# A change to a kernel

A Trainium2 kernel in raw Bass. Each change is traced through the code before it is run; then its result is given, and at the end why.

## The inputs

From the reference program:

~~~python
kernel_name = 'mk_decoder_postln_d1_seqx_r2_098e56'
~~~

The reference program's inputs, by name, type and shape:

~~~text
x: float32 [4, 1024, 512]
ctx_1024: float32 [4, 1024, 512]
mask_BxSxS2_ik1: int32 [4, 1024, 1024]
L0_attn_Wa: float32 [512, 16]
L0_attn_ba: float32 [16]
L0_attn_We: float32 [512, 16]
L0_attn_be: float32 [16]
L0_attn_Wi: float32 [512, 512]
L0_attn_Wo: float32 [512, 512]
L0_attn_Wv: float32 [512, 512]
L0_attn_Wout: float32 [512, 512]
L0_attn_chi: float32 [16]
L0_attn_beta_p: float32 [16]
L0_attn_iv_p: float32 [16]
L0_attn_ov_p: float32 [16]
L0_xattn_Wq: float32 [512, 512]
L0_xattn_bq: float32 [512]
L0_xattn_Wk: float32 [512, 512]
L0_xattn_bk: float32 [512]
L0_xattn_Wv: float32 [512, 512]
L0_xattn_bv: float32 [512]
L0_xattn_Wo: float32 [512, 512]
L0_xattn_bo: float32 [512]
L0_ffn_sim_matrix: float32 [512, 16]
L0_ffn_gates: float32 [16]
L0_ffn_q_proj: float32 [16, 512, 64]
L0_ffn_k_proj: float32 [16, 512, 64]
L0_ffn_v_proj: float32 [16, 512, 64]
L0_ffn_o_proj: float32 [16, 64, 512]
~~~

## The kernel

This version passes the check below. Parts that the changes do not touch are left out, as marked.

~~~python
import math
from contextlib import ExitStack
import concourse.bass as bass
from concourse import mybir
P = 128
B, S, D, H = 4, 1024, 512, 16
DH = D // H
KT = D // P
TT = S // P
CH = 512
NC_ = S // CH
HALF = TT // NC_
PAIRS = H // 2
EPS = 1e-5
SCALE = DH ** -0.5
MASKED = -57344.0 * 16384.0
ABSENT = -1e8
STACK_DMAS = 6
SLOTS = 3
PRING = 4
ALU = mybir.AluOpType
ACT = mybir.ActivationFunctionType
AX = mybir.AxisListType
# ... lines 24 to 28 left out
SLOT = (0, 1, 2, 0, 1, 2, 1, 0)
HALF_KINDS = ("Q", "K", "EX", "AP", "V", "CS", "st", "out", "xt", "xpad")
WIDE_KINDS = ("sm", "mneg", "sel", "RZ", "wpad")
CHUNKS = {"xk": KT, "wv": 2, "wk": 2, "wq": 2, "wo": 2}
MAXIMA = ((2, 3, 3, 3, 3, 3, 2, 2),) + ((2,) * 8,) * 4 + ((2, 3, 3, 3, 3, 3, 1, 0), (2, 2, 2, 2, 1, 0, 0, 0), (0,) * 8)
DIRECT = ((0, 1, 2, 7), (3, 4, 7), (3, 7), (3, 4, 7), (3, 7), (3, 4, 7), (3, 4, 7), tuple(range(TT)))
def block_parts(masked, p, kt):
    if not masked:
        return (0, 1)
    parts = (0, 1) if kt in DIRECT[p] else (0,)
    return parts + ((2,) if kt == TT - 1 and len(DIRECT[p]) < TT else ())
def pair_steps(masked, nxt):
    units = lambda p: [("sm", p, h, t) for h in range(2) for t in range(TT)]
    ahead = [m for p in range(1, 6) for m in units(p)] + units(7)[:7] + units(6) + units(7)[7:]
    norm_at = {n: (n,) for n in range(5)} if masked else {4: (0,)}
    steps = []
# ... lines 45 to 104 left out
def section_steps(masked, att, nxt):
    steps = []
    first = [("sm", 0, h, t) for h in range(2) for t in range(TT)]
    def with_maxima(units, rates):
        out = []
        for unit, rate in zip(units, rates):
            out.extend(unit)
            out.extend(first[:rate])
            del first[:rate]
        return out
# ... lines 115 to 143 left out
                steps += [("mask", TT + t)] + ([("mload", TT + t + 2)] if t < TT - 2 else [])
            steps += tail[t]
        steps += [("load", "wk", 0), ("load", "wk", 1)]
    else:
        steps += [step for some in tail for step in some]
    if att:
        if masked:
            steps.append(("bo",))
        steps += [("ct", t) for t in range(4)]
        for t in range(TT):
            if nxt and t < 2:
                steps += [("split", "wk", t), ("load", "wq", t)]
            steps.append(("out", t))
            if t + 4 < TT:
                steps.append(("ct", t + 4))
    elif nxt:
        for k in range(2):
            steps += [("split", "wk", k), ("load", "wq", k)]
    after = [("root",), ("ln", 0), ("ln", 1)] if att else []
    if nxt:
        store = [("store",)] if att else []
# ... lines 165 to 204 left out
class Section:
    def __init__(self, number, i, att, nxt, steps):
        self.number, self.i, self.att, self.nxt, self.steps = number, i, att, nxt, steps
        one = lambda b: bass.ds(b, 1)
        if number == 0:
            self.next_batch = one(0)
        elif number == 1:
            self.batch, self.next_batch = one(i), one(i + 1)
        else:
            self.batch = one(B - 1)
class Count:
    def __init__(self, lists, test):
        self.at = [{s: n for n, s in enumerate(s for s in steps if test(s))} for steps in lists]
        self.first, self.body = len(self.at[0]), len(self.at[1])
    def before(self, sec):
        if sec.number == 0:
            return 0
        if sec.number == 1:
            return sec.i * self.body + self.first
        return self.first + (B - 1) * self.body
    def upto(self, sec, step):
        n = self.at[sec.number][step] + 1
        if sec.number == 0:
            return n
        if sec.number == 1:
            return sec.i * self.body + self.first + n
        return self.first + (B - 1) * self.body + n
class Ring:
    def __init__(self, lists, kinds, size=2):
        self.size = size
        self.count = Count(lists, lambda s: s[0] in kinds)
        assert self.count.body % size == 0
    def place(self, sec, step):
        c, size = self.count, self.size
        n = c.at[sec.number][step]
        if sec.number == 0:
            return n % size, n // size
        if sec.number == 1:
            return (c.first + n) % size, sec.i * (c.body // size) + (c.first + n) // size
        n += c.first + (B - 1) * c.body
        return n % size, n // size
def attention(nc, masked, io):
    lists = [section_steps(masked, False, True), section_steps(masked, True, True), section_steps(masked, True, False)]
# ... lines 248 to 253 left out
        def __init__(self, test):
            self.at = [{s[1:]: n for n, s in enumerate(s for s in steps if test(s))}
                       for steps in numbered]
            self.first, self.body = len(self.at[0]), len(self.at[1])
# ... lines 258 to 281 left out
    gates = kind_count("EX")
    ctx = ExitStack()
    with ctx:
# ... lines 285 to 287 left out
        ctx.enter_context(nc.sbuf_tensor(f"arena{int(masked)}", [P, size], mybir.dt.uint8))
        start = -(-base // 64) * 64
        wide = {F32: 4, F32R: 4, BF16: 2, FP8: 1, I32: 4}
        def sb(name, shape, dt=F32, at=None):
            n = wide[dt]
            for k in shape[1:]:
                n *= k
            if at is None:
                at = start + used[0]
                used[0] += -(-n // 64) * 64
                assert used[0] + 64 <= size, (name, used[0], size)
            t = nc.alloc_sbuf_tensor_at(f"{name}_{int(masked)}", shape, dt, offset=at)
            place[name] = at
            return t
        place = {}
        sem = lambda n: ctx.enter_context(nc.semaphore(f"{n}_{int(masked)}"))
# ... lines 304 to 315 left out
        first = sb("first", [P, 4, S], F32R) if masked else qk
# ... lines 317 to 320 left out
        eye = sb("eye", [P, P])
# ... lines 322 to 339 left out
            bo = sb("bo", [P, D])
# ... lines 341 to 346 left out
        else:
# ... lines 348 to 355 left out
            over_dram = nc.dram_tensor("over_aperture", [B, H, S], F32).ap()
# ... lines 357 to 362 left out
        psum = lambda n, shape: ctx.enter_context(nc.psum_tensor(f"{n}_{int(masked)}", shape, F32))
# ... lines 364 to 366 left out
        const_in = sem("const_in")
# ... lines 368 to 373 left out
        stage_full = [sem(f"stage_full{b}") for b in range(2)]
# ... lines 375 to 416 left out
        CONSTS = 6 if masked else 7
        def chunk_parts(what, k):
            if what == "xk":
                return x_hi[:, k, :], x_lo[:, k, :]
            w = wkv if what in ("wv", "wk") else w0
            half = lambda part: w[:, part, 2 * k:2 * k + 2, :].rearrange("p k n -> p (k n)")
            return half(0), half(1)
        def alone(eng):
            eng.sem_inc(apart, 1)
        def wide_unit(eng, sec, step):
            b, n = wide_ring.place(sec, step)
            eng.wait_ge(wide_full[b], n + 1)
            return wides[b], wide_free[b]
        def half_unit(eng, sec, step):
            b, n = half_ring.place(sec, step)
            eng.wait_ge(half_full[b], n + 1)
            return halfs[b], half_free[b]
        def half_emptied(eng, sec, step):
            b, n = half_ring.place(sec, step)
            eng.wait_ge(half_free[b], n + 1)
        def pair_stacked(eng, sec, p, h, earlier=False):
            s = SLOT[p]
            n = stacks[s].before(sec) if earlier else stacks[s].upto(sec, ("stack", p))
            eng.wait_ge(stacked[s][h], n * (STACK_DMAS // 2 * 16))
        def row_landed(eng, sec, p, now):
            s = SLOT[p]
            eng.wait_ge(mrow_in[s], (rows[s].upto(sec, ("mneg", p)) if now else rows[s].before(sec)) * 16)
        def stage_landed(eng, sec, what, k):
            n = loads.upto(sec, ("load", what, k))
            b = (loads.at[sec.number]["load", what, k]) % 2
            eng.wait_ge(stage_full[b], (n + 1 - b) * 8 if sec.number != 1 else
                        sec.i * (loads.body * 8) + (loads.first + loads.at[1]["load", what, k] + 2 - b) // 2 * 16)
            return stage[:, b, :]
        block = ctx.enter_context(nc.Block(f"layer{int(masked)}"))
        @block.sync
        def _(sp):
            for t, src in ((eye, io["eye"]), (neg_eye, io["neg_eye"])):
                sp.dma_start(t[:, :], src).then_inc(const_in, 16)
            if masked:
                sp.dma_start(bq[:, :], io["bq"].rearrange("(g p) -> p g", p=P),
# ... lines 457 to 596 left out
            def split(raw, hi, lo):
                pool.tensor_scalar(hi, raw, 1.0, 0.0, ALU.mult, ALU.add)
                pool.drain()
                return pool.tensor_tensor(lo, raw, hi.bitcast(F32), ALU.subtract)
# ... lines 601 to 722 left out
            def parts(out, hi_l, lo_l, hi_r, lo_r):
                for k in range(KT):
                    for n, (a, b) in enumerate(((hi_l, hi_r), (hi_l, lo_r), (lo_l, hi_r))):
                        last = pe.matmul(out, a(k), b(k), start=(k == 0 and n == 0), stop=(k == KT - 1 and n == 2))
                return last
            def ones_rounds(p):
                return [(p, kt, part) for kt in range(TT) for part in block_parts(masked, p, kt) if part > 0]
            def chunks_ready(sec, what):
                done = ("split", what, CHUNKS[what] - 1)
                if fast(sec.number, what):
                    pe.wait_ge(lo_ready, los.upto(sec, done))
                else:
                    pe.wait_ge(pool_split, pool_splits.upto(sec, done))
# ... lines 736 to 879 left out
        def _(act):
            act.wait_ge(const_in, 16 * CONSTS)
            def run(sec):
                for step in sec.steps:
# ... lines 884 to 1018 left out
                    elif kind == "xt":
# ... lines 1020 to 1022 left out
                        act.activation(xts[c][:, :, t % HALF * P:(t % HALF + 1) * P],
                                       bank[:, :].rearrange("p (k n) -> p k n", k=KT), ACT.Copy).then_inc(free, 1)
                        if t % HALF == HALF - 1:
                            act.drain().then_inc(xt_ready, 1)
# ... lines 1027 to 1046 left out
        def _(dve):
            dve.memset(acc[:, :, :], 0.0)
            dve.sem_inc(stored, 1)
            dve.wait_ge(const_in, 16 * CONSTS)
            if masked:
                dve.memset(ones[:, :], 1.0)
# ... lines 1053 to 1090 left out
            def layer_norm(tiles):
                for q in tiles:
                    dve.tensor_scalar(y[:, q, :], y[:, q, :], mv[:, q, 0:1], rstd[:, q:q + 1],
                                      ALU.subtract, ALU.mult).then_inc(x_ready, 1)
            def turn_weights(n):
                if n == 0:
# ... lines 1097 to 1125 left out
            def run(sec):
                for step in sec.steps:
                    kind = step[0]
                    if kind in ("K", "Q") and step[1] == 0:
# ... lines 1130 to 1136 left out
                        if masked:
                            dve.scalar_tensor_tensor(out=first[:, at + 1, part], in0=bank[:, :],
                                                     scalar=(bq if kind == "Q" else bk)[:, 0:1],
                                                     in1=first[:, at, part].bitcast(F32), op0=ALU.add,
                                                     op1=ALU.subtract).then_inc(free, 1)
                        else:
                            dve.tensor_tensor(first[:, at + 1, part], bank[:, :], first[:, at, part].bitcast(F32),
                                              ALU.subtract).then_inc(free, 1)
                        dve.drain().then_inc(lo_ready, 1)
                    elif kind == "xs":
# ... lines 1147 to 1164 left out
                    elif kind == "mask":
# ... lines 1166 to 1173 left out
                        dve.tensor_scalar(mask[:, t, :], mstage[:, n % 2, :], 0, fill,
                                          ALU.is_equal, ALU.mult, saturate=False).then_inc(mstage_free, 1)
                    elif kind == "V":
                        t = step[1]
# ... lines 1178 to 1186 left out
                    elif kind == "EX":
# ... lines 1188 to 1192 left out
                        if c == 0 and sec.att:
                            dve.wait_ge(over_sent, sections.before(sec) * 16)
                            alone(dve)
                        dve.wait_ge(gate_exp, gates.upto(sec, step))
                        alone(dve)
                        over = over_gate[:, c * CH:(c + 1) * CH]
# ... lines 1199 to 1297 left out
                            root(sec, 1, ("root",))
                        layer_norm(range(HALF + 2 * n, HALF + 2 * n + 2))
            run(Section(0, None, False, True, lists[0]))
            with dve.Fori(0, B - 1) as i:
                run(Section(1, i, True, True, lists[1]))
            run(Section(2, None, True, False, lists[2]))
WS, WK = 2, 2
E = 16
HD = 64
WIDE = E * HD
FK = WIDE // P
RING = 8
INV = HD ** -0.5
BANK_KINDS = ("lg", "p", "turn", "out", "score", "prob_t", "pv", "mixed_t", "pad")
def key_halves(t):
    return range(1 if t < HALF else NC_)
def token_slot(g, tile):
    two, one, now, nxt, after = (tile(n) for n in range(g - 2, g + 3))
    keys = key_halves(one[1]) if one else ()
    order = [
        ("load", after), ("split", nxt), ("square", nxt),
        ("p", now, 0), ("turn", one), ("out", two), ("p", now, 1),
        *[("score", one, c) for c in keys],
        ("norm_root", nxt), ("var_root", two), ("p", now, 2), ("ln", two), ("p", now, 3),
        *[("prob_t", one, c) for c in keys],
        ("lg", nxt), ("p", now, 4), ("pv", one), ("store", two), ("p", now, 5), ("mixed_t", one, 0), ("mixed_t", one, 1),
        ("route", nxt),
    ]
    return [step for step in order if step[1]]
def token_sections():
    opening = lambda n: (1, n) if n >= 0 else None
    inner = lambda n: (n // TT, n % TT)
    closing = lambda n: (0, n) if n < TT else None
    first = [("load", (1, 0)), ("w", 0), ("w", 1), ("load", (1, 1)), ("split", (1, 0)), ("square", (1, 0)),
             ("lg", (1, 0)), ("norm_root", (1, 0)), ("route", (1, 0))]
    for step in token_slot(0, opening) + token_slot(1, opening):
        if step[0] == "p" and step[1] == (1, 0) and step[2]:
            first += [("w", 2 * step[2]), ("w", 2 * step[2] + 1)]
        if step[0] == "p" and step[1] == (1, 1) and step[2] < 4:
            first.append(("w", 12 + step[2]))
        first.append(step)
    body = [step for g in range(2, TT + 2) for step in token_slot(g, inner)]
    body += [("pad", n) for n in range(-sum(step[0] in BANK_KINDS for step in body) % RING)]
    return first, body, [step for g in range(2, TT + 2) for step in token_slot(g, closing)]
def expert_layer(nc, io):
    lists = [list(steps) for steps in token_sections()]
    ring = Ring(lists, BANK_KINDS, RING)
    ctx = ExitStack()
    with ctx:
# ... lines 1347 to 1349 left out
        ctx.enter_context(nc.sbuf_tensor("arena_e", [P, size], mybir.dt.uint8))
        def sb(name, shape, dt=F32):
            n = 4
            for k in shape[1:]:
                n *= k
            at = start + used[0]
            used[0] += -(-n // 64) * 64
            assert used[0] + 64 <= size, (name, used[0], size)
            return nc.alloc_sbuf_tensor_at(f"{name}_e", shape, dt, offset=at)
        sem = lambda n: ctx.enter_context(nc.semaphore(f"{n}_e"))
        w_in = sb("w_in", [P, 6, 2, KT, CH], F32R)
        w_out = sb("w_out", [P, 2, FK, D], F32R)
        w_stage = sb("w_stage", [P, WS, WK, CH])
        x_raw = sb("x_raw", [P, 2, KT, P])
        x = sb("x", [P, 2, 2, KT, P], F32R)
        y = sb("y", [P, TT, D])
        weighted = sb("weighted", [P, 2, 2 * CH])
        qk = sb("qk", [P, 2, 2, HD])
        v = sb("v", [P, TT, HD])
# ... lines 1369 to 1373 left out
        mixed_t = sb("mixed_t", [P, 2, FK, P], F32R)
        eye = sb("eye", [P, P])
        causal = sb("causal", [P, P])
        lower = sb("lower", [P, E, E])
        beats = sb("beats", [P, E, E])
        sim_raw = sb("sim_raw", [P, KT, E])
        sim_sq = sb("sim_sq", [P, KT, E])
        sim = sb("sim", [P, 2, KT, E], F32R)
        ones = sb("ones", [P, P])
        norm = sb("norm", [P, 4, E])
        gates = sb("gates", [P, E])
        lg = sb("lg", [P, E])
        pick = sb("pick", [P, E])
        rw = sb("rw", [P, TT, E])
        small = sb("small", [P, 8])
        sums = sb("sums", [P, TT])
        root = sb("root", [P, TT])
        junk = sb("junk", [P, D])
        nmax = sb("nmax", [P, 2, 2])
# ... lines 1393 to 1395 left out
        mv = sb("mv", [P, TT, 2])
        sd = sb("sd", [P, TT])
        rstd = sb("rstd", [P, TT])
        tmp = sb("tmp", [P, TT])
        bank_of = [ctx.enter_context(nc.psum_tensor(f"work{b}_e", [P, CH], F32)) for b in range(RING)]
        const_in = sem("const_in")
        setup = sem("setup")
        apart = sem("apart")
        norm_sem = sem("norm_sem")
        work_full = [sem(f"work_full{b}") for b in range(RING)]
        work_free = [sem(f"work_free{b}") for b in range(RING)]
        stage_full = [sem(f"stage_full{b}") for b in range(WS)]
        stage_free = sem("stage_free")
        w_hi = sem("w_hi")
        w_ready = sem("w_ready")
        x_in = [sem(f"x_in{b}") for b in range(2)]
        y_in = [sem(f"y_in{b}") for b in range(2)]
        x_hi = sem("x_hi")
        x_ready = sem("x_ready")
        squared = sem("squared")
# ... lines 1416 to 1428 left out
        var_ready = sem("var_ready")
        rstd_ready = sem("rstd_ready")
        y_ready = sem("y_ready")
        stored = sem("stored")
        w_chunks = [w_in[:, w, :, k:k + WK, :] for w in range(6) for k in range(0, KT, WK)]
        w_chunks += [w_out[:, :, k:k + WK, :] for k in range(0, FK, WK)]
        keys = lambda t, c: min(CH, (t + 1) * P - c * CH)
        scored = lambda t: sum(len(key_halves(q)) for q in range(t))
        def token_tile(sec, tile):
            if sec.number == 0:
                return tile[1]
            if sec.number == 1:
                return sec.i * TT + (tile[0] * TT + tile[1])
            return (B - 1) * TT + tile[1]
        def score_no(sec, tile, c):
            n = scored(tile[1]) + c
            if sec.number == 0:
                return n
            if sec.number == 1:
                return sec.i * scored(TT) + (tile[0] * scored(TT) + n)
            return (B - 1) * scored(TT) + n
        def full(eng, sec, step):
            b, n = ring.place(sec, step)
            eng.wait_ge(work_full[b], n + 1)
            return bank_of[b], work_free[b]
        def alone(eng):
            eng.sem_inc(apart, 1)
        block = ctx.enter_context(nc.Block("experts"))
        @block.sync
        def _(sp):
            for t, src in ((eye, io["eye"]), (causal, io["causal"])):
                sp.dma_start(t[:, :], src).then_inc(const_in, 16)
            sp.dma_start(sim_raw[:, :, :], io["sim"].rearrange("(k p) e -> p k e", p=P)).then_inc(const_in, 16)
            sp.dma_start(gates[:, :], io["gates"].partition_broadcast(P)).then_inc(const_in, 16)
            sp.dma_start(lower[:, :, :], io["lower"].partition_broadcast(P)).then_inc(const_in, 16)
            def run(sec):
                for step in sec.steps:
                    kind = step[0]
                    if kind == "load":
                        tile = step[1]
                        t = tile[1]
                        n = token_tile(sec, tile)
                        batch = sec.next_batch if tile[0] else sec.batch
                        if sec.number or t >= 2:
                            sp.wait_ge(x_ready, n - 1)
                            alone(sp)
                        if sec.number:
                            sp.wait_ge(stored, n * 16 - (4 * 16 - 1))
                            alone(sp)
                        sp.dma_start(x_raw[:, t % 2, :, :], io["src_t"][batch, :, t * P:(t + 1) * P]
                                     .rearrange("b (k p) s -> p (b k) s", p=P)).then_inc(x_in[t % 2], 16)
                        sp.dma_start(y[:, t, :], io["res"][batch, t * P:(t + 1) * P, :]
                                     .rearrange("b p d -> (b p) d")).then_inc(y_in[t % 2], 16)
                    elif kind == "w":
                        n = step[1]
                        if n >= WS:
                            sp.wait_ge(stage_free, n - WS + 1)
                        w, k = n // (KT // WK), n % (KT // WK) * WK
                        if w < 6:
                            src = io[("wq", "wk", "wv")[w // 2]][k * P:(k + WK) * P, (w % 2) * CH:(w % 2 + 1) * CH]
                        else:
                            k = (n - 6 * KT // WK) * WK
                            src = io["wo"][k * P:(k + WK) * P, :]
                        sp.dma_start(w_stage[:, n % WS, :, :], src.rearrange("(k p) n -> p k n", p=P))\
                          .then_inc(stage_full[n % WS], 16)
                    elif kind == "store":
                        t = step[1][1]
                        sp.wait_ge(y_ready, token_tile(sec, step[1]) + 1)
                        alone(sp)
                        sp.dma_start(io["out"][sec.batch, t * P:(t + 1) * P, :].rearrange("b p d -> (b p) d"), y[:, t, :])\
                          .then_inc(stored, 16)
            run(Section(0, None, False, True, lists[0]))
            with sp.Fori(0, B - 1) as i:
                run(Section(1, i, True, True, lists[1]))
            run(Section(2, None, True, False, lists[2]))
            sp.wait_ge(stored, 1 + B * TT * 16)
        @block.gpsimd
        def _(pool):
            pool.sem_inc(stored, 1)
            def run(sec):
                for step in sec.steps:
                    kind = step[0]
                    if kind == "split":
                        b = step[1][1] % 2
                        pool.wait_ge(x_hi, token_tile(sec, step[1]) + 1)
                        alone(pool)
                        pool.tensor_tensor(x[:, b, 1, :, :], x_raw[:, b, :, :], x[:, b, 0, :, :].bitcast(F32), ALU.subtract)
                        pool.drain().then_inc(x_ready, 1)
                    elif kind == "p" and step[2] % 2:
                        _, tile, w = step
                        t = tile[1]
                        pool.wait_ge(weighted_in, token_tile(sec, tile) * 3 + (w // 2 + 1))
                        alone(pool)
                        buf = weighted[:, (3 * t + w // 2) % 2, :]
                        for n in (CH, CH // 2, CH // 4):
                            pool.tensor_tensor(buf[:, 0:n], buf[:, 0:n], buf[:, n:2 * n], ALU.add)
                            pool.drain()
                        dst = qk[:, t % 2, w // 2, :] if w < 4 else v[:, t, :]
                        pool.tensor_tensor(dst, buf[:, 0:HD], buf[:, HD:2 * HD], ALU.add)
                        pool.drain().then_inc(summed, 1)
                    elif kind == "ln":
                        t = step[1][1]
                        pool.wait_ge(rstd_ready, token_tile(sec, step[1]) + 1)
                        alone(pool)
                        pool.tensor_scalar(y[:, t, :], y[:, t, :], mv[:, t, 0:1], rstd[:, t:t + 1],
                                           ALU.subtract, ALU.mult)
                        pool.drain().then_inc(y_ready, 1)
            run(Section(0, None, False, True, lists[0]))
            with pool.Fori(0, B - 1) as i:
                run(Section(1, i, True, True, lists[1]))
            run(Section(2, None, True, False, lists[2]))
        @block.tensor
        def _(pe):
            pe.wait_ge(setup, 1)
            pe.wait_ge(norm_sem, 1)
            for k in range(KT):
                last = pe.matmul(bank_of[0][:, 0:E], ones[:, :], sim_sq[:, k, :], start=(k == 0), stop=(k == KT - 1))
            last.then_inc(norm_sem, 1)
            pe.wait_ge(norm_sem, 5)
            def parts(out, hi_l, lo_l, hi_r, lo_r, tiles=KT):
                for k in range(tiles):
                    for n, (a, b) in enumerate(((hi_l, hi_r), (hi_l, lo_r), (lo_l, hi_r))):
                        last = pe.matmul(out, a(k), b(k), start=(k == 0 and n == 0),
                                         stop=(k == tiles - 1 and n == 2))
                return last
            def run(sec):
                for step in sec.steps:
# ... lines 1556 to 1570 left out
                    elif kind == "p":
                        w = step[2]
                        if sec.number == 0 and t == 0:
                            pe.wait_ge(w_ready, (w + 1) * KT // WK)
                        last = parts(bank[:, :], lambda k: x[:, t % 2, 0, k, :], lambda k: x[:, t % 2, 1, k, :],
                                     lambda k: w_in[:, w, 0, k, :], lambda k: w_in[:, w, 1, k, :])
# ... lines 1577 to 1586 left out
                    elif kind == "prob_t":
                        c = step[2]
                        pe.wait_ge(prob_ready, score_no(sec, tile, c) + 1)
                        for j in range(keys(t, c) // P):
                            last = pe.transpose(bank[:, j * P:(j + 1) * P], prob[:, c * CH + j * P:c * CH + (j + 1) * P],
# ... lines 1592 to 1605 left out
                    elif kind == "out":
                        if sec.number == 1 and t == 0:
                            pe.wait_ge(w_ready, len(w_chunks))
                            alone(pe)
                        pe.wait_ge(lo_ready, number * 2 + 2)
# ... lines 1611 to 1620 left out
        def _(act):
# ... lines 1622 to 1625 left out
            act.drain().then_inc(norm_sem, 1)
            def run(sec):
                for step in sec.steps:
                    kind = step[0]
                    if kind == "w":
                        n = step[1]
                        act.wait_ge(stage_full[n % WS], 16 * (n // WS + 1))
                        act.activation(w_chunks[n][:, 0, :, :], w_stage[:, n % WS, :, :], ACT.Copy).then_inc(w_hi, 1)
                        continue
                    if kind == "pad":
                        bank, free = full(act, sec, step)
                        alone(act)
                        act.drain().then_inc(free, 1)
                        continue
# ... lines 1640 to 1642 left out
                    if kind == "split":
                        act.wait_ge(x_in[t % 2], (number + (2 - t % 2)) * 8)
                        alone(act)
                        if sec.number or t >= 2:
                            act.wait_ge(weighted_in, number * 3 - 3)
                            alone(act)
                        act.activation(x[:, t % 2, 0, :, :], x_raw[:, t % 2, :, :], ACT.Copy).then_inc(x_hi, 1)
                    elif kind == "square":
                        act.wait_ge(y_in[t % 2], (number + (2 - t % 2)) * 8)
                        alone(act)
                        act.activation(junk[:, :], y[:, t, :], ACT.Square, accum_out=sums[:, t:t + 1])
                        act.drain().then_inc(squared, 1)
                    elif kind == "norm_root":
                        act.wait_ge(squared, number + 1)
                        alone(act)
                        act.activation(root[:, t:t + 1], sums[:, t:t + 1], ACT.Sqrt)
# ... lines 1659 to 1669 left out
                    elif kind == "turn":
                        bank, free = full(act, sec, step)
                        alone(act)
                        act.activation(q_t[:, :], bank[0:HD, 0:P], ACT.Copy)
                        act.activation(k_t[:, t * P:(t + 1) * P], bank[0:HD, P:2 * P], ACT.Copy).then_inc(free, 1)
                        act.drain().then_inc(turned_in, 1)
                    elif kind == "score":
# ... lines 1677 to 1685 left out
                    elif kind == "prob_t":
# ... lines 1687 to 1689 left out
                        act.activation(prob_t[:, c * 4:c * 4 + keys(t, c) // P, :].rearrange("p k n -> p (k n)"),
                                       bank[:, 0:keys(t, c)], ACT.Copy).then_inc(free, 1)
                        if c == key_halves(t)[-1]:
                            act.drain().then_inc(prob_t_ready, 1)
# ... lines 1694 to 1700 left out
            with act.Fori(0, B - 1) as i:
                run(Section(1, i, True, True, lists[1]))
            run(Section(2, None, True, False, lists[2]))
        @block.vector
        def _(dve):
            dve.memset(ones[:, :], 1.0)
            dve.wait_ge(const_in, 16 * 5)
            dve.tensor_tensor(sim_sq[:, :, :], sim_raw[:, :, :], sim_raw[:, :, :], ALU.mult)
            dve.drain().then_inc(setup, 1)
            dve.engine_nop().then_inc(norm_sem, 1)
            dve.wait_ge(norm_sem, 2)
            dve.tensor_copy(norm[:, 0, :], bank_of[0][:, 0:E])
            dve.tensor_scalar(gates[:, :], gates[:, :], -87.0, None, ALU.max)
            dve.drain().then_inc(norm_sem, 1)
            dve.wait_ge(norm_sem, 4)
            def better_root(out, sq, root_, hold):
                dve.tensor_scalar(root_, root_, 1e-12, None, ALU.max)
                dve.drain()
                dve.reciprocal(hold, root_)
                dve.drain()
                dve.tensor_tensor(hold, hold, sq, ALU.mult)
                dve.drain()
                dve.tensor_tensor(hold, hold, root_, ALU.add)
                dve.drain()
                dve.tensor_scalar(out, hold, 0.5, 1e-12, ALU.mult, ALU.max)
                dve.drain()
# ... lines 1727 to 1732 left out
            dve.drain()
            dve.reciprocal(gates[:, :], norm[:, 2, :])
            dve.tensor_copy(sim[:, 0, :, :], sim_sq[:, :, :])
            dve.drain()
            dve.tensor_tensor(sim[:, 1, :, :], sim_sq[:, :, :], sim[:, 0, :, :].bitcast(F32), ALU.subtract)
            dve.drain().then_inc(norm_sem, 1)
            def route(sec, step, number, t):
                dve.wait_ge(rooted, number + 1)
                alone(dve)
                better_root(small[:, 1:2], sums[:, t:t + 1], root[:, t:t + 1], small[:, 2:3])
                dve.reciprocal(small[:, 1:2], small[:, 1:2])
                bank, free = full(dve, sec, ("lg", step[1]))
                alone(dve)
                dve.drain()
                dve.scalar_tensor_tensor(out=lg[:, :], in0=bank[:, 0:E], scalar=small[:, 1:2], in1=gates[:, :],
                                         op0=ALU.mult, op1=ALU.subtract).then_inc(free, 1)
                dve.drain()
                me = lg[:, :].unsqueeze(2).to_broadcast([P, E, E])
                other = lg[:, :].unsqueeze(1).to_broadcast([P, E, E])
                weight = rw[:, t, :]
                dve.tensor_tensor(beats[:, :, :], other, me, ALU.is_equal)
                dve.drain()
                dve.tensor_tensor(beats[:, :, :], beats[:, :, :], lower[:, :, :], ALU.mult)
                dve.drain()
                dve.tensor_reduce(weight, beats[:, :, :], AX.X, ALU.add)
                dve.drain()
                dve.tensor_tensor(beats[:, :, :], other, me, ALU.is_gt)
                dve.drain()
                dve.tensor_reduce(pick[:, :], beats[:, :, :], AX.X, ALU.add)
                dve.drain()
                dve.tensor_tensor(weight, weight, pick[:, :], ALU.add)
                dve.tensor_scalar(lg[:, :], lg[:, :], 0.0, None, ALU.max)
                dve.drain()
                dve.tensor_reduce(small[:, 3:4], lg[:, :], AX.X, ALU.max)
                dve.drain()
                dve.tensor_scalar(pick[:, :], lg[:, :], small[:, 3:4], None, ALU.subtract)
                dve.drain().then_inc(pick_in, 1)
                dve.tensor_scalar(small[:, 4:5], small[:, 3:4], 0.0, None, ALU.is_le)
                dve.tensor_scalar(lg[:, :], lg[:, :], 0.0, None, ALU.is_gt)
                dve.drain()
                dve.tensor_scalar(weight, weight, 2.0, small[:, 4:5], ALU.is_lt, ALU.mult)
                dve.drain()
                dve.tensor_tensor(weight, weight, lg[:, :], ALU.add)
                dve.wait_ge(pick_out, number + 1)
                alone(dve)
                dve.drain()
                dve.tensor_tensor(weight, weight, pick[:, :], ALU.mult)
                dve.drain()
                dve.tensor_reduce(small[:, 5:6], weight, AX.X, ALU.add)
                dve.drain()
                dve.reciprocal(small[:, 6:7], small[:, 5:6])
                dve.drain()
                dve.tensor_scalar(weight, weight, small[:, 6:7], None, ALU.mult)
                dve.drain()
            def run(sec):
                for step in sec.steps:
                    kind = step[0]
                    if kind == "w":
                        n = step[1]
                        w = w_chunks[n]
                        dve.wait_ge(w_hi, n + 1)
                        dve.tensor_tensor(w[:, 1, :, :], w_stage[:, n % WS, :, :], w[:, 0, :, :].bitcast(F32),
                                          ALU.subtract).then_inc(stage_free, 1)
                        dve.drain().then_inc(w_ready, 1)
                        continue
                    if kind == "pad":
                        continue
                    tile = step[1]
                    t = tile[1]
                    number = token_tile(sec, tile)
                    if kind == "route":
                        route(sec, step, number, t)
                    elif kind == "p":
                        w = step[2]
                        bank, free = full(dve, sec, step)
                        alone(dve)
                        if w % 2 == 0 and (sec.number or 3 * t + w // 2 >= 2):
                            dve.wait_ge(summed, number * 3 + (w // 2 - 1))
                            alone(dve)
# ... lines 1812 to 1835 left out
                    elif kind == "pv":
                        bank, free = full(dve, sec, step)
                        alone(dve)
                        last_c = key_halves(t)[-1]
                        dve.wait_ge(prob_ready, score_no(sec, tile, last_c) + 1)
                        alone(dve)
                        over = rtot[:, t % 2:t % 2 + 1]
# ... lines 1843 to 1892 left out
def constants():
    import numpy as np
    eye = np.eye(P, dtype=np.float32)
    sign = np.where(np.arange(P) % DH < DH // 2, 1.0, -1.0).astype(np.float32).reshape(P, 1)
    return {"eye": eye, "neg_eye": -eye, "sign": sign,
            "causal": np.where(np.arange(P)[None, :] > np.arange(P)[:, None], np.float32(-1e30), np.float32(0)),
            "lower": np.tril(np.ones((E, E), np.float32), -1)}
def turned(a, axes):
    import numpy as np
    return np.ascontiguousarray(np.transpose(a, axes))
def program(nc, ins, out):
    scratch = lambda name, shape: nc.dram_tensor(name, shape, F32).ap()
# ... lines 1905 to 1908 left out
        wv=ins["L0_attn_Wv"], wo=ins["L0_attn_Wout"], wo_swapped=ins["Wout_swapped"],
        wo_turned=scratch("wo_turned", [D, D]), wa=ins["L0_attn_Wa"], we=ins["L0_attn_We"], ba=ins["L0_attn_ba"],
        be=ins["L0_attn_be"], beta=ins["L0_attn_beta_p"], iv=ins["L0_attn_iv_p"], ov=ins["L0_attn_ov_p"],
# ... lines 1912 to 1919 left out
        wk=ins["k_proj_t"], wv=ins["v_proj_t"], wo=ins["o_proj"], out=out, eye=ins["eye"],
        causal=ins["causal"], lower=ins["lower"]))
def kernel(**inputs):
# ... lines 1923 to 1942 left out
    ins = {name: nc.dram_tensor(name, a.shape, mybir.dt.from_np(a.dtype), kind="ExternalInput").ap()
           for name, a in arrays.items()}
    out = nc.dram_tensor("out", (B, S, D), F32, kind="ExternalOutput").ap()
# ... lines 1946 to 1949 left out
~~~

## The check

Each version is built for the chip and then run in the instruction-level simulator with its race detector on. The run must end, and the outputs must be finite and agree with the reference within bounds. A version can fail by a data race, a semaphore race, a deadlock, NaN or inf, wrong values, a read of memory that it has not written, or a refusal by the build. The simulator fills memory that was never written with NaN and refuses most reads of bytes that still belong to an earlier tile.

## Change 1, to the kernel above

~~~diff
--- before.py
+++ after.py
@@ -147,9 +147,11 @@
     else:
         steps += [step for some in tail for step in some]
     if att:
-        if masked:
+        if masked and nxt:
             steps.append(("bo",))
         steps += [("ct", t) for t in range(4)]
+        if masked and not nxt:
+            steps.append(("bo",))
         for t in range(TT):
             if nxt and t < 2:
                 steps += [("split", "wk", t), ("load", "wq", t)]
@@ -1301,7 +1303,7 @@
             with dve.Fori(0, B - 1) as i:
                 run(Section(1, i, True, True, lists[1]))
             run(Section(2, None, True, False, lists[2]))
-WS, WK = 2, 2
+WK = 2
 E = 16
 HD = 64
 WIDE = E * HD
@@ -1320,7 +1322,7 @@
         *[("score", one, c) for c in keys],
         ("norm_root", nxt), ("var_root", two), ("p", now, 2), ("ln", two), ("p", now, 3),
         *[("prob_t", one, c) for c in keys],
-        ("lg", nxt), ("p", now, 4), ("pv", one), ("store", two), ("p", now, 5), ("mixed_t", one, 0), ("mixed_t", one, 1),
+        ("lg", nxt), ("p", now, 4), ("raw", nxt), ("pv", one), ("store", two), ("p", now, 5), ("mixed_t", one, 0), ("mixed_t", one, 1),
         ("route", nxt),
     ]
     return [step for step in order if step[1]]
@@ -1328,11 +1330,11 @@
     opening = lambda n: (1, n) if n >= 0 else None
     inner = lambda n: (n // TT, n % TT)
     closing = lambda n: (0, n) if n < TT else None
-    first = [("load", (1, 0)), ("w", 0), ("w", 1), ("load", (1, 1)), ("split", (1, 0)), ("square", (1, 0)),
-             ("lg", (1, 0)), ("norm_root", (1, 0)), ("route", (1, 0))]
+    first = [("load", (1, 0)), ("w", 0), ("w", 1), ("split", (1, 0)), ("square", (1, 0)), ("w", 2),
+             ("lg", (1, 0)), ("norm_root", (1, 0)), ("w", 3), ("raw", (1, 0)), ("route", (1, 0)), ("load", (1, 1))]
     for step in token_slot(0, opening) + token_slot(1, opening):
-        if step[0] == "p" and step[1] == (1, 0) and step[2]:
-            first += [("w", 2 * step[2]), ("w", 2 * step[2] + 1)]
+        if step[0] == "p" and step[1] == (1, 0) and 0 < step[2] < 5:
+            first += [("w", 2 * step[2] + 2), ("w", 2 * step[2] + 3)]
         if step[0] == "p" and step[1] == (1, 1) and step[2] < 4:
             first.append(("w", 12 + step[2]))
         first.append(step)
@@ -1359,7 +1361,8 @@
         sem = lambda n: ctx.enter_context(nc.semaphore(f"{n}_e"))
         w_in = sb("w_in", [P, 6, 2, KT, CH], F32R)
         w_out = sb("w_out", [P, 2, FK, D], F32R)
-        w_stage = sb("w_stage", [P, WS, WK, CH])
+        w_in_raw = nc.alloc_sbuf_tensor_at("w_in_raw_e", [P, 6, 2, KT, CH], F32, offset=start)
+        w_out_raw = nc.alloc_sbuf_tensor_at("w_out_raw_e", [P, 2, FK, D], F32, offset=start + 4 * 6 * 2 * KT * CH)
         x_raw = sb("x_raw", [P, 2, KT, P])
         x = sb("x", [P, 2, 2, KT, P], F32R)
         y = sb("y", [P, TT, D])
@@ -1383,6 +1386,7 @@
         norm = sb("norm", [P, 4, E])
         gates = sb("gates", [P, E])
         lg = sb("lg", [P, E])
+        lg_raw = sb("lg_raw", [P, E])
         pick = sb("pick", [P, E])
         rw = sb("rw", [P, TT, E])
         small = sb("small", [P, 8])
@@ -1399,13 +1403,13 @@
         tmp = sb("tmp", [P, TT])
         bank_of = [ctx.enter_context(nc.psum_tensor(f"work{b}_e", [P, CH], F32)) for b in range(RING)]
         const_in = sem("const_in")
+        sim_in = sem("sim_in")
         setup = sem("setup")
         apart = sem("apart")
         norm_sem = sem("norm_sem")
         work_full = [sem(f"work_full{b}") for b in range(RING)]
         work_free = [sem(f"work_free{b}") for b in range(RING)]
-        stage_full = [sem(f"stage_full{b}") for b in range(WS)]
-        stage_free = sem("stage_free")
+        w_landed = [sem(f"w_landed{n}") for n in range(4)]
         w_hi = sem("w_hi")
         w_ready = sem("w_ready")
         x_in = [sem(f"x_in{b}") for b in range(2)]
@@ -1432,6 +1436,8 @@
         stored = sem("stored")
         w_chunks = [w_in[:, w, :, k:k + WK, :] for w in range(6) for k in range(0, KT, WK)]
         w_chunks += [w_out[:, :, k:k + WK, :] for k in range(0, FK, WK)]
+        w_raws = [w_in_raw[:, w, 1, k:k + WK, :] for w in range(6) for k in range(0, KT, WK)]
+        w_raws += [w_out_raw[:, 1, k:k + WK, :] for k in range(0, FK, WK)]
         keys = lambda t, c: min(CH, (t + 1) * P - c * CH)
         scored = lambda t: sum(len(key_halves(q)) for q in range(t))
         def token_tile(sec, tile):
@@ -1456,11 +1462,8 @@
         block = ctx.enter_context(nc.Block("experts"))
         @block.sync
         def _(sp):
-            for t, src in ((eye, io["eye"]), (causal, io["causal"])):
-                sp.dma_start(t[:, :], src).then_inc(const_in, 16)
-            sp.dma_start(sim_raw[:, :, :], io["sim"].rearrange("(k p) e -> p k e", p=P)).then_inc(const_in, 16)
-            sp.dma_start(gates[:, :], io["gates"].partition_broadcast(P)).then_inc(const_in, 16)
-            sp.dma_start(lower[:, :, :], io["lower"].partition_broadcast(P)).then_inc(const_in, 16)
+            sp.dma_start(sim_raw[:, :, :], io["sim"].rearrange("(k p) e -> p k e", p=P)).then_inc(sim_in, 16)
+            sp.dma_start(gates[:, :], io["gates"].partition_broadcast(P)).then_inc(sim_in, 16)
             def run(sec):
                 for step in sec.steps:
                     kind = step[0]
@@ -1472,6 +1475,8 @@
                         if sec.number or t >= 2:
                             sp.wait_ge(x_ready, n - 1)
                             alone(sp)
+                            sp.wait_ge(squared, n - 1)
+                            alone(sp)
                         if sec.number:
                             sp.wait_ge(stored, n * 16 - (4 * 16 - 1))
                             alone(sp)
@@ -1480,24 +1485,31 @@
                         sp.dma_start(y[:, t, :], io["res"][batch, t * P:(t + 1) * P, :]
                                      .rearrange("b p d -> (b p) d")).then_inc(y_in[t % 2], 16)
                     elif kind == "w":
-                        n = step[1]
-                        if n >= WS:
-                            sp.wait_ge(stage_free, n - WS + 1)
-                        w, k = n // (KT // WK), n % (KT // WK) * WK
-                        if w < 6:
-                            src = io[("wq", "wk", "wv")[w // 2]][k * P:(k + WK) * P, (w % 2) * CH:(w % 2 + 1) * CH]
-                        else:
-                            k = (n - 6 * KT // WK) * WK
-                            src = io["wo"][k * P:(k + WK) * P, :]
-                        sp.dma_start(w_stage[:, n % WS, :, :], src.rearrange("(k p) n -> p k n", p=P))\
-                          .then_inc(stage_full[n % WS], 16)
+                        continue
                     elif kind == "store":
                         t = step[1][1]
                         sp.wait_ge(y_ready, token_tile(sec, step[1]) + 1)
                         alone(sp)
                         sp.dma_start(io["out"][sec.batch, t * P:(t + 1) * P, :].rearrange("b p d -> (b p) d"), y[:, t, :])\
                           .then_inc(stored, 16)
-            run(Section(0, None, False, True, lists[0]))
+            def weights(chunks):
+                for n in chunks:
+                    if n >= 8 and n % 2 == 0:
+                        sp.wait_ge(w_landed[n // 2 % 4], 32)
+                    w, k = n // (KT // WK), n % (KT // WK) * WK
+                    if w < 6:
+                        src = io[("wq", "wk", "wv")[w // 2]][k * P:(k + WK) * P, (w % 2) * CH:(w % 2 + 1) * CH]
+                    else:
+                        k = (n - 6 * KT // WK) * WK
+                        src = io["wo"][k * P:(k + WK) * P, :]
+                    sp.dma_start(w_raws[n], src.rearrange("(k p) n -> p k n", p=P))\
+                      .then_inc(w_landed[n // 2 % 4], 16)
+            run(Section(0, None, False, True, lists[0][:1]))
+            for t, src in ((eye, io["eye"]), (causal, io["causal"])):
+                sp.dma_start(t[:, :], src).then_inc(const_in, 16)
+            sp.dma_start(lower[:, :, :], io["lower"].partition_broadcast(P)).then_inc(const_in, 16)
+            weights(range(len(w_chunks)))
+            run(Section(0, None, False, True, lists[0][1:]))
             with sp.Fori(0, B - 1) as i:
                 run(Section(1, i, True, True, lists[1]))
             run(Section(2, None, True, False, lists[2]))
@@ -1545,6 +1557,7 @@
                 last = pe.matmul(bank_of[0][:, 0:E], ones[:, :], sim_sq[:, k, :], start=(k == 0), stop=(k == KT - 1))
             last.then_inc(norm_sem, 1)
             pe.wait_ge(norm_sem, 5)
+            pe.wait_ge(const_in, 16 * 3)
             def parts(out, hi_l, lo_l, hi_r, lo_r, tiles=KT):
                 for k in range(tiles):
                     for n, (a, b) in enumerate(((hi_l, hi_r), (hi_l, lo_r), (lo_l, hi_r))):
@@ -1629,8 +1642,8 @@
                     kind = step[0]
                     if kind == "w":
                         n = step[1]
-                        act.wait_ge(stage_full[n % WS], 16 * (n // WS + 1))
-                        act.activation(w_chunks[n][:, 0, :, :], w_stage[:, n % WS, :, :], ACT.Copy).then_inc(w_hi, 1)
+                        act.wait_ge(w_landed[n // 2 % 4], 32 * (n // 8 + 1))
+                        act.activation(w_chunks[n][:, 0, :, :], w_raws[n], ACT.Copy).then_inc(w_hi, 1)
                         continue
                     if kind == "pad":
                         bank, free = full(act, sec, step)
@@ -1704,7 +1717,7 @@
         @block.vector
         def _(dve):
             dve.memset(ones[:, :], 1.0)
-            dve.wait_ge(const_in, 16 * 5)
+            dve.wait_ge(sim_in, 16 * 2)
             dve.tensor_tensor(sim_sq[:, :, :], sim_raw[:, :, :], sim_raw[:, :, :], ALU.mult)
             dve.drain().then_inc(setup, 1)
             dve.engine_nop().then_inc(norm_sem, 1)
@@ -1736,16 +1749,15 @@
             dve.drain()
             dve.tensor_tensor(sim[:, 1, :, :], sim_sq[:, :, :], sim[:, 0, :, :].bitcast(F32), ALU.subtract)
             dve.drain().then_inc(norm_sem, 1)
+            dve.wait_ge(const_in, 16 * 3)
             def route(sec, step, number, t):
                 dve.wait_ge(rooted, number + 1)
                 alone(dve)
                 better_root(small[:, 1:2], sums[:, t:t + 1], root[:, t:t + 1], small[:, 2:3])
                 dve.reciprocal(small[:, 1:2], small[:, 1:2])
-                bank, free = full(dve, sec, ("lg", step[1]))
-                alone(dve)
-                dve.drain()
-                dve.scalar_tensor_tensor(out=lg[:, :], in0=bank[:, 0:E], scalar=small[:, 1:2], in1=gates[:, :],
-                                         op0=ALU.mult, op1=ALU.subtract).then_inc(free, 1)
+                dve.drain()
+                dve.scalar_tensor_tensor(out=lg[:, :], in0=lg_raw[:, :], scalar=small[:, 1:2], in1=gates[:, :],
+                                         op0=ALU.mult, op1=ALU.subtract)
                 dve.drain()
                 me = lg[:, :].unsqueeze(2).to_broadcast([P, E, E])
                 other = lg[:, :].unsqueeze(1).to_broadcast([P, E, E])
@@ -1791,8 +1803,8 @@
                         n = step[1]
                         w = w_chunks[n]
                         dve.wait_ge(w_hi, n + 1)
-                        dve.tensor_tensor(w[:, 1, :, :], w_stage[:, n % WS, :, :], w[:, 0, :, :].bitcast(F32),
-                                          ALU.subtract).then_inc(stage_free, 1)
+                        dve.tensor_tensor(w[:, 1, :, :], w_raws[n], w[:, 0, :, :].bitcast(F32),
+                                          ALU.subtract)
                         dve.drain().then_inc(w_ready, 1)
                         continue
                     if kind == "pad":
@@ -1802,6 +1814,11 @@
                     number = token_tile(sec, tile)
                     if kind == "route":
                         route(sec, step, number, t)
+                    elif kind == "raw":
+                        bank, free = full(dve, sec, ("lg", tile))
+                        alone(dve)
+                        dve.tensor_copy(lg_raw[:, :], bank[:, 0:E]).then_inc(free, 1)
+                        dve.drain()
                     elif kind == "p":
                         w = step[2]
                         bank, free = full(dve, sec, step)
~~~

### Trace

1. The hunks, in order.
 - `section_steps`: for the masked last section (`not nxt`), `("bo",)` moves from before to after `("ct", 0..3)`.
 - `WS` and `w_stage` go. `w_in_raw` and `w_out_raw` become F32 views at `start` and `start + 4*6*2*KT*CH`.
 - New step `("raw", nxt)` and new buffer `lg_raw` [128,16]. The opening list is reordered and the `w` steps are redistributed.
 - `sim_in` and `w_landed[0..3]` replace part of `const_in`, `stage_full` and `stage_free`.
 - `load` gains a wait on `squared`. All weight DMAs are issued together on the sync queue.
 - PE gains a wait on `const_in` 48. Act and DVE `w` steps use `w_raws`. `route` reads `lg_raw`.

2. The `bo` move. Does anything in `ct` 0..3 need it, or does it shift a ring? `HALF_KINDS` and `WIDE_KINDS` contain neither `bo` nor `ct`, so those two rings keep their places. `bo` still precedes `("out", 0)` in the one list that every engine walks. The engine branches for `bo` and `ct` are left out, so nothing printed gives a fault here.

3. The aliases. `w_in` is the first `sb` call, so it sits at `start + used[0]`; the initial `used` is in a left-out line. Its size is 6·2·4·512·4 = 98304 bytes, a multiple of 64, and `w_out` follows at +98304. The raw offset 4·6·2·4·512 is also 98304. For n = 0, `w_raws[0]` is `w_in_raw[:, 0, 1, 0:2, :]`, the same bytes as `w_chunks[0][:, 1]`. For n = 11 it is w = 5, k = 2 on both sides; n = 12 and 15 are `w_out` k = 0 and k = 6 on both. No chunk overlaps another's raw bytes. Space shrinks by 8192 bytes and grows by 64.

4. The in-place split. Act reads the raw half and writes the hi half, with `.then_inc(w_hi, 1)` on that instruction. DVE waits `w_hi, n + 1`, then writes lo over raw with `dve.tensor_tensor(w[:, 1, :, :], w_raws[n], w[:, 0, :, :]...)`. Could the overwrite hurt? Output and first input have identical addresses and patterns; the overlap hazard in the Trainium skill's "VectorE: DVE Perf Modes" page concerns partially overlapping single-source copies in two-port mode, while this is an fp32 two-tensor op at 1×. Act's read has finished by the `w_hi` increment. PE reads lo only after `dve.drain().then_inc(w_ready, 1)`. Operand shapes are [128,2,512] throughout, and both SBUF inputs start at partition 0.

5. Weight semaphores. There are 12 + 4 = 16 chunks. Chunks 0 and 1 go to `w_landed[0]`, 2 and 3 to [1], 4 and 5 to [2], 6 and 7 to [3], and 8 and 9 to [0] again. Act waits 32 for n = 0..7 and 64 for n = 8..15. Can a partial sum from several DMAs satisfy 32? The "DMA: Bandwidth & Descriptors" page of the Trainium skill warns that shared counts can mix when two DMAs are in flight. Here 32 is the full total of both DMAs on that semaphore, and the later pair is issued only after `sp.wait_ge(w_landed[n // 2 % 4], 32)`. At n = 8 the wait is on [0], at n = 14 on [3]. Likewise 64 needs all four. The removed `stage_free` guarded reuse of a staging slot; each chunk now has its own bytes and is written by DMA once.

6. Weight order. The opening gives w0, w1, then w2, w3. Before `p (1,0) 1` come 4 and 5; before p2, 6 and 7; before p3, 8 and 9; before p4, 10 and 11. Tile (1,1) brings 12..15 before p0..p3. So n rises 0..15 without gaps, as `w_hi` and `w_ready` need. PE waits `(w + 1) * KT // WK` = 2, 4, 6, 8, 10, 12. For p5, chunks 10 and 11 are already placed before p4. `("out", ...)` in section 1 waits 16, which section 0 supplies.

7. Constants. `sim_raw` and `gates` are the two 16s of `sim_in`; DVE waits 32 before squaring and before clamping `gates`. `eye`, `causal` and `lower` total 48. PE waits 48 before its step loop, so the transposes see `eye`. DVE waits 48 before `route`, so `lower` is in. Act's opening (1622 to 1625) and score branch are left out, so an own `const_in` wait or a direct read of `causal` there cannot be judged. The printed `norm_sem` chain runs 1, 2, 3, 4, 5 unchanged.

8. Loads. The sync queue does load (1,0), constants, 16 weights, then load (1,1). Load (1,2) has n = 2: `x_ready` ≥ 1 and `squared` ≥ 1, so split and square of token 0 are done. Could the new wait deadlock? In slot g the load is token g+2 and needs squares through token g, whose square sits in slot g−1. In section 1 with i = 0, g = 2, n = 4 needs `squared` 3, supplied in the opening and slots 0 and 1. The last body load, (1,3) at i = 2, is n = 27 and needs 26, met by earlier squares. For `y_in`, parity 1: token 1 waits 16, token 3 waits 32, and the DMA for token 3 is issued only after token 1's square. Act's `split (1,1)` comes after route (1,0), and sync waits on nothing from it before issuing load (1,1).

9. `raw`. DVE waits the `lg` bank full with `full(dve, sec, ("lg", tile))`, copies 16 columns, increments `free` once and drains. The old release in `route` is gone, so each bank is still freed exactly once. `raw` is not in `BANK_KINDS`, so ring counts and pads stand. PE emits lg before p4; DVE reads lg after p4 and before pv, with no later PE step needed. Does `lg_raw` get overwritten early? Raw and route are on DVE and alternate per tile, with drains both after the copy and after the reading `scalar_tensor_tensor`. `small[:, 1:2]` is drained before use as a scalar. Sync, gpsimd and DVE fall through or handle the new kind; PE's and Act's heads are partly unseen, but `tile = step[1]` fits it as it fits `route`.

10. Could the reordered opening close a cycle? Act: w0, w1, split, square, w2, norm_root, w3, route. DVE: w0..w3, raw, route. PE: lg. DVE's w3 needs Act's w3, which follows norm_root; that needs only `squared`, from Act itself. PE's lg needs the gpsimd split, which needs Act's split. Act's route follows everything DVE needs before `pick_in`. No cycle appears.

11. Forecast. No fault follows from the printed lines. The riskiest access is the raw weight landing inside the lo half of `w_in`, closed by `act.wait_ge(w_landed[n // 2 % 4], 32 * (n // 8 + 1))` and `dve.wait_ge(w_hi, n + 1)`. The residual doubt is the unseen `bo` branch and Act's opening. A pass is expected.

Verdict before the run: it passes the check (chance of passing: 84 in 100).

### Result

The version passed the check. It also gave the right result on a Trainium2 chip.

## Why change 1 passed

A near version failed with a semaphore race:

~~~text
SemaphoreRace: SP (I-20698) increments semaphore 234:y_in1_e from 16 to 32 and is not ordered after Activation (I-24602)'s wait for it >= 16, which can be met by SP (I-20690) (incremented it to 16) and also by this update: on hardware the wait may pass after either.
~~~

From that version to this one:

~~~diff
--- before.py
+++ after.py
@@ -1476,4 +1476,6 @@
                             sp.wait_ge(x_ready, n - 1)
                             alone(sp)
+                            sp.wait_ge(squared, n - 1)
+                            alone(sp)
                         if sec.number:
                             sp.wait_ge(stored, n * 16 - (4 * 16 - 1))
~~~

The place that could break most easily is `y_in`, one semaphore shared by every second `y` load. Act's square of token 1 waits for `y_in[1]` ≥ (1 + 1)·8 = 16; the load of token 3 adds 16 more. In the near version that load waited only for `x_ready` ≥ 2, which shows that two splits finished. On Act the square follows the split, so nothing showed that token 1's `y` had landed or that Act's wait for it had passed. The message says exactly this: SP (I-20698) takes `y_in1_e` from 16 to 32, unordered after Act's wait for 16.

`sp.wait_ge(squared, n - 1)` closes it: at n = 3, two squares are complete, token 1's wait among them. The rule comes from the message. The Trainium skill's DMA page gives the hardware ground: two DMAs in flight on one semaphore can together fill a count.

The kernel before the change was protected indirectly. Before loading token 3, SP had issued chunk 11 after `stage_free` ≥ 10. That needed Act's copy of chunk 9, which follows square (1, 1) in Act's list. The change removed that chain. Later sections also have `stored`, from n = 5 on: the store of token n−5 follows `var_root`, behind the square of n−2 in Act's list.

The trace in hindsight. The forecast was right. Step 8 decided it: token 1 waits 16, token 3 waits 32, and the load of token 3 follows token 1's square; those numbers recount correctly. Step 5 accounts for the removed `stage_free` only as a guard of staging slots; it also held the load of token 3 behind Act's square of token 1, so the link to the new wait was missed, and step 11 names the weight landing as riskiest. Step 2 rested on the unseen `bo` branch, step 7 on Act's opening and score branch, and steps 9 and 10 on unseen heads and Act's `route`. The pass settles those doubts for the simulator, and the chip's right result supports them for that run.

To carry over. When a change removes waits from a DMA queue, list what else they ordered. For each semaphore shared by successive loads, check that a load which the consumer's wait does not count is issued only after that wait is shown to have passed, or after the increments which that wait counts are shown to be in, for example by the issuer's own wait for the full count, as with `w_landed` here.
